# Multi-head graph attention with ELU, residual and layer normalisation

A Trainium2 kernel in raw Bass, and a series of changes to it. Each change is traced through the code, then its result is given.

For each batch the Tensor engine turns `x` into `xT`, projects it through `w_aug`, turns 128-row adjacency tiles, and multiplies 0/1 masks held as fp8 codes by `values` in `row_tile`, one unit per head and half of the rows. The Scalar engine evacuates PSUM and makes signs and exponentials, the Vector engine codes adjacency, builds masks and normalises, GpSimd scales values and finishes row sums, and the sync engine issues every DMA. The printed tables fit `NK`, `NI` and `UB` equal to 8, `NCH` and `NP` equal to 4 and `H` equal to 4, so a batch has 16 adjacency tiles and eight slots, each slot handling two tiles. Work on the next batch's `x` is spread over the slots by `x_pairs_at`, which compares a step with `NI * k + t - X_START`. Each engine runs its own program in order, and counting semaphores such as `adj_coded`, `adj_turned`, `x_kept` and `wh_kept` order the engines against one another.

## The inputs

The reference program's inputs, by name, type and shape:

~~~text
x: float32 [8, 2048, 256]
adj: int32 [8, 2048, 2048]
L0_gnn_W: float32 [256, 256]
L0_gnn_a_src: float32 [4, 64]
L0_gnn_a_dst: float32 [4, 64]
~~~

## The kernel

This version passes the check below.

~~~python
import numpy as np
import concourse.bass as bass
from concourse import mybir
from contextlib import ExitStack
F32, F16, BF16 = mybir.dt.float32, mybir.dt.float16, mybir.dt.bfloat16
F8, I32, U8 = mybir.dt.float8e4, mybir.dt.int32, mybir.dt.uint8
ALU, ACT, AX = mybir.AluOpType, mybir.ActivationFunctionType, mybir.AxisListType
ON_SCALAR = (4, 3, 3, 3)
def gat_resnorm(nc, x, adj, w, a_src, a_dst, out):
    B, N, D = x.shape
    H, F = a_src.shape
    P = 128
    NK = N // (2 * P)
    NJ = 2 * NK
    HALF = N // 2
    NI = HALF // P
    C = F + 1
    UB = 2 * H
    NCH = NK // 2
    NP = NI // 2
    DC = D // P
    WC = D + 2 * H
    SLOPE = 0.2
    ONE = 8
    BIG = float(2.0 ** 100)
    VSCALE = float(2.0 ** 14)
    TINY = float(2.0 ** -80)
    ONES = ONE * 0x01010101
    x_pairs = x.rearrange("b (k p e) d -> b k p e d", p=P, e=2)
    out_pairs = out.rearrange("b (k p e) d -> b k p e d", p=P, e=2)
    adj_tiles = adj.rearrange("b (t p) j -> (b t) p j", p=P)
    s_rows = nc.dram_tensor("s_rows", (B, H, N), F32).ap()
    ctx = ExitStack()
    with ctx:
        def sb(name, shape, dt):
            return ctx.enter_context(nc.sbuf_tensor(name, shape, dt))
        def pb(name, shape, dt):
            return ctx.enter_context(nc.psum_tensor(name, shape, dt))
        def sem(name):
            return ctx.enter_context(nc.semaphore(name))
        pos = sb("pos", [P, 2, NK, 2 * HALF], U8)
        neg = sb("neg", [P, 2, NK, 2 * HALF], U8)
        sign = sb("sign", [P, 2, 2, 2 * HALF], U8)
        adjT = sb("adjT", [P, 2, NK, 2 * HALF], U8)
        adj_in = sb("adj_in", [P, 2, N // 2], I32)
        adj_code = sb("adj_code", [P, 2, N], U8)
        values = sb("values", [P, H, NJ, 2, 2 * C], F16)
        wh = sb("wh", [P, NJ, H, C], F32)
        sd = sb("sd", [P, 2 * H, NK, 2], F32)
        s_bc = sb("s_bc", [P, 2, HALF], F32)
        x_in = sb("x_in", [P, 2, 2, D], F32)
        xT = sb("xT", [P, 2, DC, P], F32)
        w_aug = sb("w_aug", [P, DC, WC], F32)
        sums = sb("sums", [P, 2, 2, 2, 2 * C], F32)
        part = sb("part", [P, 2, 2, C], F32)
        row = sb("row", [P, NI, C], F32)
        heads = sb("heads", [P, 2, NI, H * F], F32)
        resid = sb("resid", [P, 2, 2, D], F32)
        expo = sb("expo", [P, 2, D], F32)
        scaled = sb("scaled", [P, NK, C], F32)
        wh_sum = sb("wh_sum", [P, 2, H, F], F32)
        mean_w = sb("mean_w", [P, P], F32)
        id32 = sb("id32", [P, P], F32)
        id16 = sb("id16", [P, P], BF16)
        ones = sb("ones", [P, NJ * H], F32)
        neg_d = sb("neg_d", [P, H, NK, 2], F32)
        big_d = sb("big_d", [P, H, NK, 2], F32)
        shifted = sb("shifted", [P, H, NJ], F32)
        above = sb("above", [P, 3, H, NJ], F32)
        edge = sb("edge", [P, 2, H, NJ], F32)
        edge_n = sb("edge_n", [P, 2, H, NJ], F32)
        alpha_next = sb("alpha_next", [P, 2, H, NJ], F32)
        alpha = sb("alpha", [P, 2, H, NJ], F32)
        fold_next = sb("fold_next", [P, H, C], F32)
        fold = sb("fold", [P, H, C], F32)
        small = sb("small", [P, 64], F32)
        top, top_all = small[:, 0:H + 1], small[:, 5:5 + H + 1]
        w_top = small[:, 10:14]
        recip, recip_w = small[:, 14:14 + NI], small[:, 22:22 + NI]
        stats = small[:, 30:42].rearrange("p (t n) -> p t n", t=2)
        moments = small[:, 42:46].rearrange("p (t n) -> p t n", t=2)
        var_eps, rstd, minus_half = small[:, 46:48], small[:, 48:50], small[:, 50:52]
        sT = x_in[0:H * NK, 0, 0, :].rearrange("p (n e) -> p n e", e=2)
        a_bc = values[:, 0, :, :, :].rearrange("p a b c -> p (a b c)").bitcast(F32)[:, 0:2 * H * F]
        a_prod = values[:, 1, :, :, :].rearrange("p a b c -> p (a b c)").bitcast(F32)[:, 0:H * F]
        acc = pb("acc", [P, 4, 512], F32)
        adj_ps = pb("adj_ps", [P, NK, P], BF16)
        wh_ps = pb("wh_ps", [P, 2, 512], F32)
        x_ps = pb("x_ps", [P, 512], F32)
        xT_ps = x_ps[:, :].rearrange("p (e c n) -> p e c n", e=2, c=DC)
        sT_ps = wh_ps[0:H * NK, 0, 0:2 * P].rearrange("p (e n) -> p e n", e=2)
        waits_passed = sem("waits_passed")
        w_loaded = sem("w_loaded")
        x_loaded = [sem(f"x_loaded{i}") for i in range(2)]
        s_loaded = [sem(f"s_loaded{i}") for i in range(2)]
        resid_loaded = [sem(f"resid_loaded{i}") for i in range(2)]
        adj_loaded = [sem(f"adj_loaded{i}") for i in range(2)]
        s_stored = sem("s_stored")
        out_stored = [sem(f"out_stored{i}") for i in range(2)]
        consts_made = sem("consts_made")
        waug_made = sem("waug_made")
        adj_coded = sem("adj_coded")
        adj_turned = sem("adj_turned")
        adj_kept = sem("adj_kept")
        x_turned = sem("x_turned")
        x_kept = sem("x_kept")
        wh_made = sem("wh_made")
        wh_kept = sem("wh_kept")
        s_turned = sem("s_turned")
        s_kept = sem("s_kept")
        d_flipped = sem("d_flipped")
        big_made = sem("big_made")
        scalar_signs = sem("scalar_signs")
        vector_signs = sem("vector_signs")
        masks_made = sem("masks_made")
        sums_made = sem("sums_made")
        sums_kept = sem("sums_kept")
        sums_read = sem("sums_read")
        part_steps = sem("part_steps")
        recip_made = sem("recip_made")
        heads_made = sem("heads_made")
        values_scaled = sem("values_scaled")
        highs_made = sem("highs_made")
        values_made = sem("values_made")
        tops_made = sem("tops_made")
        tops_shared = sem("tops_shared")
        factor_steps = sem("factor_steps")
        exps_made = sem("exps_made")
        wh_added = sem("wh_added")
        mean_made = sem("mean_made")
        fold_made = sem("fold_made")
        latched = sem("latched")
        wtop_latched = sem("wtop_latched")
        elu_exp = sem("elu_exp")
        norm_steps = sem("norm_steps")
        rstd_made = sem("rstd_made")
        out_made = sem("out_made")
        NCONST = 9
        LEAD = 2
        NF = 9
        NS = 7
        NADD = NJ // 2 - 1
        def wait(eng, s, value):
            if not isinstance(value, int) or value > 0:
                eng.wait_ge(s, value)
        def apart(eng):
            eng.sem_inc(waits_passed, 1)
        def batches(eng, body):
            body(0, True, False)
            with eng.Fori(1, B - 1) as b:
                body(b, False, False)
            body(B - 1, False, True)
        X_START = NI * 2 + 2
        def x_step(q):
            return 3 * q
        def x_pairs_at(k, t, later):
            return [q for q in range(NK) if x_step(q) + later == NI * k + t - X_START]
        V_START = NCH * (UB - 2) + 2
        def value_step_at(b, k, c, first, last):
            if k < H:
                n = NCH * (UB + k) + c - V_START
                return None if first or n >= 4 * H else (b, n // 4, n % 4)
            n = NCH * k + c - V_START
            return None if last or n < 0 else (b + 1, n // 4, n % 4)
        X_LOADS = [(1, 1), (1, 3), (2, 1), (2, 2), (3, 0), (3, 2), (4, 0), (4, 1)]
        block = ctx.enter_context(nc.Block())
        @block.sync
        def _(sp):
            def load_x(b, q):
                wait(sp, x_turned, NK * b + q - 1)
                apart(sp)
                if q == 0:
                    wait(sp, s_stored, 16 * b)
                apart(sp)
                sp.dma_start(x_in[:, q % 2, :, :], x_pairs[b, q, :, :, :]).then_inc(x_loaded[q % 2], 16)
            def load_s(b, k):
                u = UB * b + k
                if k == 0:
                    wait(sp, s_stored, 16 * (b + 1))
                    apart(sp)
                wait(sp, scalar_signs, NCH * (u - 1))
                apart(sp)
                wait(sp, vector_signs, (4 * NCH - sum(ON_SCALAR)) * (u - 1))
                apart(sp)
                half, h = k // H, k % H
                sp.dma_start(s_bc[:, k % 2, :],
                             s_rows[b, h:h + 1, half * HALF:(half + 1) * HALF].to_broadcast([P, HALF])
                             ).then_inc(s_loaded[k % 2], 16)
            def store_s(b):
                wait(sp, s_kept, b + 1)
                apart(sp)
                sp.dma_start(s_rows[b, :, :].rearrange("h (k n) -> (h k) n", k=NK),
                             x_in[0:H * NK, 0, 0, :]).then_inc(s_stored, 16)
            def load_resid(b, k):
                wait(sp, out_stored[k % 2], 8 * (UB * b + k - k % 2))
                apart(sp)
                sp.dma_start(resid[:, k % 2, :, :], x_pairs[b, k, :, :, :]).then_inc(resid_loaded[k % 2], 16)
            def store_out(b, k):
                r = UB * b + k
                wait(sp, out_made, 2 * (r + 1))
                apart(sp)
                sp.dma_start(out_pairs[b, k, :, :, :], resid[:, k % 2, :, :]).then_inc(out_stored[k % 2], 16)
            for c in range(DC):
                sp.dma_start(w_aug[:, c, 0:D], w[c * P:(c + 1) * P, :]).then_inc(w_loaded, 16)
            for i, a in enumerate((a_src, a_dst)):
                sp.dma_start(a_bc[:, i * H * F:(i + 1) * H * F],
                             a.rearrange("(o h) f -> o (h f)", o=1).to_broadcast([P, H * F])
                             ).then_inc(w_loaded, 16)
            def load_adj(n, i):
                wait(sp, adj_coded, 2 * (n - 1) + i + 1)
                apart(sp)
                sp.dma_start(adj_in[:, i, :], adj_tiles[n, :, i * (N // 2):(i + 1) * (N // 2)]
                             ).then_inc(adj_loaded[i], 16)
            for q in range(NK):
                load_x(0, q)
                load_adj(q, 0)
                load_adj(q, 1)
            for n in range(NI, NI + 4):
                load_adj(n, 0)
                load_adj(n, 1)
            store_s(0)
            load_s(0, 0)
            load_s(0, 1)
            load_adj(NI + 4, 0)
            def slot(b, k, first, last):
                if k < UB - 2:
                    load_s(b, k + 2)
                elif not last:
                    load_s(b + 1, k + 2 - UB)
                if not (first and k < 5):
                    store_out(b if k >= 5 else b - 1, (k - 5) % UB)
                if not (first and k < 3):
                    load_resid(b if k >= 3 else b - 1, (k - 3) % UB)
                for c in range(NCH):
                    n = 2 * k + NI + 4 + (c + 1) // 2
                    if not last or n < 2 * NI:
                        load_adj(2 * NI * b + n, (c + 1) % 2)
                    if not last and (k, c) in X_LOADS:
                        load_x(b + 1, X_LOADS.index((k, c)))
                if k == UB - 3 and not last:
                    store_s(b + 1)
            def body(b, first, last):
                for k in range(UB):
                    slot(b, k, first, last)
            batches(sp, body)
            for k in range(3, UB):
                store_out(B - 1, k)
                if k + 2 < UB and k >= 3:
                    load_resid(B - 1, k + 2)
            for i in range(2):
                sp.wait_ge(out_stored[i], 16 * UB * B // 2)
        @block.gpsimd
        def _(pool):
            def scale_values(b, h, i):
                g, t0 = i // 2, (i % 2) * NK
                step = 4 * (H * b + h) + i
                if i == 0:
                    wait(pool, factor_steps, NF * (b + 1))
                wait(pool, values_made, step)
                pool.tensor_tensor(scaled[:, :, :], wh[:, t0:t0 + NK, h, :],
                                   edge_n[:, g, h, t0:t0 + NK].unsqueeze(2).to_broadcast([P, NK, C]),
                                   ALU.mult).then_inc(values_scaled, 1)
            def low_values(b, h, i):
                g, t0 = i // 2, (i % 2) * NK
                step = 4 * (H * b + h) + i
                wait(pool, highs_made, step + 1)
                pool.tensor_tensor(values[:, h, t0:t0 + NK, g, C:2 * C], scaled[:, :, :],
                                   values[:, h, t0:t0 + NK, g, 0:C], ALU.subtract).then_inc(values_made, 1)
            def share_tops(b):
                wait(pool, tops_made, 2 * (b + 1))
                apart(pool)
                pool.partition_all_reduce(top_all[:, :], top[:, :], P, bass.bass_isa.ReduceOp.max
                                          ).then_inc(tops_shared, 1)
            def add_wh(b, adds):
                for i in adds:
                    a = wh[:, 0:2, :, 0:F] if i == 0 else wh_sum[:, :, :, :]
                    wait(pool, wh_kept, 2 * (NK * b + i + 2))
                    if i == 0:
                        wait(pool, mean_made, b)
                    wait(pool, wh_added, NADD * b + i)
                    pool.tensor_tensor(wh_sum[:, :, :, :], a, wh[:, 2 * i + 2:2 * i + 4, :, 0:F],
                                       ALU.add).then_inc(wh_added, 1)
            def latch(b):
                wait(pool, heads_made, UB * b)
                wait(pool, exps_made, 4 * (b + 1))
                wait(pool, fold_made, b + 1)
                wait(pool, part_steps, 3 * NP * UB * b)
                apart(pool)
                pool.tensor_scalar(alpha[:, :, :, :], alpha_next[:, :, :, :], 1.0, 0.0, ALU.mult, ALU.add
                                   ).then_inc(latched, 1)
                pool.tensor_scalar(fold[:, :, :], fold_next[:, :, :], 1.0, 0.0, ALU.mult, ALU.add
                                   ).then_inc(latched, 1)
                wait(pool, latched, 2 * (b + 1))
            def epilogue(b, k, c):
                half, h, i = k // H, k % H, c % 2
                m = NP * (UB * b + k) + c
                t0 = half * NI + 2 * c
                s = sums[:, i, :, :, :]
                wait(pool, sums_kept, m + 1)
                wait(pool, part_steps, 3 * m)
                pool.tensor_tensor(part[:, :, :, :], s[:, :, :, 0:C], s[:, :, :, C:2 * C], ALU.add
                                   ).then_inc(sums_read, 1)
                wait(pool, sums_read, m + 1)
                al = alpha[:, :, h, t0:t0 + 2].rearrange("p g t -> p t g").unsqueeze(3)
                pool.tensor_tensor(part[:, :, :, :], part[:, :, :, :], al.to_broadcast([P, 2, 2, C]),
                                   ALU.mult).then_inc(part_steps, 1)
                wait(pool, part_steps, 3 * m + 1)
                r = row[:, 2 * c:2 * c + 2, :]
                pool.tensor_tensor(r, part[:, :, 0, :], part[:, :, 1, :], ALU.add).then_inc(part_steps, 1)
                wait(pool, part_steps, 3 * m + 2)
                pool.tensor_tensor(r, r, fold[:, h, :].unsqueeze(1).to_broadcast([P, 2, C]), ALU.add
                                   ).then_inc(part_steps, 1)
            def finish_heads(b, k):
                half, h = k // H, k % H
                u = UB * b + k
                wait(pool, recip_made, 2 * (u + 1))
                wait(pool, out_made, 2 * (UB * b + half * H - H))
                pool.tensor_tensor(heads[:, half, :, h * F:(h + 1) * F], row[:, :, 0:F],
                                   recip_w[:, :].unsqueeze(2).to_broadcast([P, NI, F]), ALU.mult
                                   ).then_inc(heads_made, 1)
                wait(pool, heads_made, u + 1)
            def inv_std(b, k):
                r = UB * b + k
                wait(pool, norm_steps, NS * (r + 1))
                pool.tensor_tensor(rstd[:, :], var_eps[:, :], minus_half[:, :], ALU.pow).then_inc(rstd_made, 1)
            for ident in (id32, id16):
                pool.memset(ident[:, :], 0.0).then_inc(consts_made, 1)
            pool.memset(mean_w[:, :], TINY / N).then_inc(consts_made, 1)
            pool.memset(minus_half[:, :], -0.5).then_inc(consts_made, 1)
            pool.memset(ones[:, :], 1.0).then_inc(consts_made, 1)
            pool.memset(fold_next[:, :, :], TINY).then_inc(consts_made, 1)
            pool.memset(wh[:, :, :, F:C], 1.0).then_inc(consts_made, 1)
            pool.wait_ge(consts_made, NCONST - 2)
            for ident in (id32, id16):
                pool.affine_select(out=ident[:, :], in_=ident[:, :], compare_op=ALU.not_equal, fill=1.0, base=0,
                                   pattern=[[-1, P]], channel_multiplier=1).then_inc(consts_made, 1)
            add_wh(0, range(NADD))
            share_tops(0)
            for h in range(H):
                for i in range(4):
                    scale_values(0, h, i)
                    low_values(0, h, i)
            def slot(b, k, first, last):
                if not (first and k == 0):
                    finish_heads(b if k else b - 1, (k - 1) % UB)
                if k == 0:
                    latch(b)
                for c in range(NP):
                    v = value_step_at(b, k, c, first, last)
                    if v:
                        scale_values(*v)
                    if k == UB - 3 and c == 3 and not last:
                        share_tops(b + 1)
                    epilogue(b, k, c)
                    if v:
                        low_values(*v)
                    if not last:
                        adds = {(4, 0): (0, 1, 2), (5, 0): (3, 4), (5, 3): (5,), (6, 0): (6,)}.get((k, c), ())
                        add_wh(b + 1, adds)
                if not (first and k < 4):
                    inv_std(b if k >= 4 else b - 1, (k - 4) % UB)
            def body(b, first, last):
                for k in range(UB):
                    slot(b, k, first, last)
            batches(pool, body)
            finish_heads(B - 1, UB - 1)
            for k in range(4, UB):
                inv_std(B - 1, k)
        @block.scalar
        def _(act):
            def keep_xT(b, q):
                wait(act, x_turned, NK * b + q + 1)
                wait(act, wh_made, NK * b + q)
                act.activation(xT[:, :, :, :], xT_ps, ACT.Copy).then_inc(x_kept, 1)
            def keep_wh(b, q):
                wait(act, wh_made, NK * b + q + 1)
                if q == 0:
                    wait(act, values_made, 4 * H * b)
                    wait(act, wh_added, NADD * b)
                    wait(act, factor_steps, NF * b)
                    wait(act, d_flipped, b)
                    wait(act, s_turned, b)
                act.activation(wh[:, 2 * q:2 * q + 2, :, 0:F],
                               wh_ps[:, :, 0:D].rearrange("p e (h f) -> p e h f", h=H), ACT.Copy
                               ).then_inc(wh_kept, 1)
                act.activation(sd[:, :, q, :], wh_ps[:, :, D:WC].rearrange("p e c -> p c e"), ACT.Copy
                               ).then_inc(wh_kept, 1)
            def factor_exps(b):
                def f(n):
                    wait(act, factor_steps, NF * b + n)
                wait(act, latched, 2 * b)
                f(4)
                act.activation(edge[:, 0, :, :], shifted[:, :, :], ACT.Exp).then_inc(exps_made, 1)
                act.activation(edge[:, 1, :, :], shifted[:, :, :], ACT.Exp, scale=SLOPE).then_inc(exps_made, 1)
                f(7)
                act.activation(alpha_next[:, 0, :, :], above[:, 1, :, :], ACT.Exp, scale=1 - SLOPE
                               ).then_inc(exps_made, 1)
                act.activation(alpha_next[:, 1, :, :], above[:, 2, :, :], ACT.Exp, scale=SLOPE - 1
                               ).then_inc(exps_made, 1)
            def make_big(b):
                wait(act, wh_kept, 2 * NK * (b + 1))
                wait(act, scalar_signs, NCH * UB * b)
                act.activation(big_d[:, :, :, :], sd[:, H:2 * H, :, :], ACT.Copy, scale=BIG).then_inc(big_made, 1)
                wait(act, big_made, b + 1)
            def signs(b, k, c):
                h = k % H
                m = NCH * (UB * b + k) + c
                if c == 0:
                    wait(act, s_loaded[k % 2], 8 * (UB * b + k - k % 2) + 16)
                wait(act, masks_made, 2 * (m - 1))
                apart(act)
                for i in range(ON_SCALAR[c]):
                    kk, e = i // 2, i % 2
                    a = act.activation(sign[:, c % 2, kk, e:2 * HALF:2].bitcast(F8), s_bc[:, k % 2, :], ACT.Relu,
                                       bias=big_d[:, h, 2 * c + kk, e:e + 1], scale=BIG, saturate=False)
                a.then_inc(scalar_signs, 1)
            def keep_sums(b, k, c):
                m = NP * (UB * b + k) + c
                bank = (2 * c) % 4
                wait(act, sums_made, m + 1)
                wait(act, sums_read, m - 1)
                act.activation(sums[:, c % 2, :, :, :].rearrange("p t g n -> p t (g n)"),
                               acc[:, bank:bank + 2, 0:4 * C], ACT.Copy).then_inc(sums_kept, 1)
            def elu_part(b, k):
                half, c, r = k // H, k % H, UB * b + k
                wait(act, heads_made, UB * b + (half + 1) * H)
                wait(act, norm_steps, NS * (r - 1) + 2)
                act.activation(expo[:, :, :], heads[:, half, 2 * c:2 * c + 2, :], ACT.Exp).then_inc(elu_exp, 1)
            def high_values(b, h, i):
                g, t0 = i // 2, (i % 2) * NK
                step = 4 * (H * b + h) + i
                wait(act, values_scaled, step + 1)
                if i == 0:
                    wait(act, sums_made, NP * (UB * b - H + h + 1))
                act.activation(values[:, h, t0:t0 + NK, g, 0:C], scaled[:, :, :], ACT.Copy).then_inc(highs_made, 1)
            for q in range(NK):
                keep_xT(0, q)
                keep_wh(0, q)
            make_big(0)
            factor_exps(0)
            for h in range(H):
                for i in range(4):
                    high_values(0, h, i)
                signs(0, 0, h)
            for c in range(LEAD):
                signs(0, 1, c)
            def slot(b, k, first, last):
                for c in range(NCH):
                    if not last:
                        for t in (2 * c, 2 * c + 1):
                            for q in x_pairs_at(k, t, 4):
                                keep_wh(b + 1, q)
                            for q in x_pairs_at(k, t, 1):
                                keep_xT(b + 1, q)
                    ahead = k + 1 + (c + LEAD) // NCH
                    if ahead == UB and c + LEAD == NCH and not last:
                        make_big(b + 1)
                    if ahead < UB:
                        signs(b, ahead, (c + LEAD) % NCH)
                    elif not last:
                        signs(b + 1, ahead - UB, (c + LEAD) % NCH)
                    v = value_step_at(b, k, c, first, last)
                    if v:
                        high_values(*v)
                    keep_sums(b, k, c)
                    if c == 0 and k == UB - 2 and not last:
                        factor_exps(b + 1)
                    if c == 2 and not (first and k < 4):
                        elu_part(b if k >= 4 else b - 1, (k - 4) % UB)
            def body(b, first, last):
                for k in range(UB):
                    slot(b, k, first, last)
            batches(act, body)
            for k in range(4, UB):
                elu_part(B - 1, k)
        @block.vector
        def _(dve):
            def code_adj(n, i, half):
                wait(dve, adj_loaded[half], 16 * (n + 1))
                if half == 0:
                    wait(dve, adj_turned, n - 1)
                dve.tensor_scalar(adj_code[:, i, half * (N // 2):(half + 1) * (N // 2)], adj_in[:, half, :],
                                  0.0, float(ONE - 1), ALU.is_gt, ALU.add).then_inc(adj_coded, 1)
            def keep_adj(n, g, half, t):
                wait(dve, adj_turned, n + 1)
                wait(dve, masks_made, 2 * NCH * H * (g - 1))
                dve.tensor_copy(adjT[:, half, :, 2 * t * P:2 * (t + 1) * P].bitcast(I32),
                                adj_ps[:, :, :].bitcast(I32)).then_inc(adj_kept, 1)
            def keep_s(b):
                wait(dve, s_turned, b + 1)
                wait(dve, x_turned, NK * (b + 1))
                dve.tensor_copy(sT.rearrange("p n e -> p e n"), sT_ps).then_inc(s_kept, 1)
            def tops(b):
                wait(dve, wh_kept, 2 * NK * (b + 1))
                wait(dve, tops_shared, b)
                dve.tensor_reduce(top[:, 0:H], sd[:, H:2 * H, :, :], AX.XY, ALU.max).then_inc(tops_made, 1)
                dve.tensor_reduce(top[:, H:H + 1], wh[:, :, :, 0:F], AX.XYZ, ALU.max,
                                  apply_absolute_value=True).then_inc(tops_made, 1)
            def factors(b):
                n = [0]
                def step(ins):
                    n[0] += 1
                    ins.then_inc(factor_steps, 1)
                    wait(dve, factor_steps, NF * b + n[0])
                s = sd[:, 0:H, :, :].rearrange("p h k e -> p h (k e)")
                d = sd[:, H:2 * H, :, :].rearrange("p h k e -> p h (k e)")
                D_bc = top_all[:, 0:H].unsqueeze(2).to_broadcast([P, H, NJ])
                wait(dve, tops_shared, b + 1)
                wait(dve, wtop_latched, b)
                step(dve.tensor_scalar(w_top[:, 0:1], top_all[:, H:H + 1], 1e-30, None, ALU.max))
                step(dve.reciprocal(w_top[:, 1:2], w_top[:, 0:1]))
                step(dve.tensor_scalar(w_top[:, 2:3], w_top[:, 1:2], VSCALE, None, ALU.mult))
                step(dve.tensor_tensor(shifted[:, :, :], d, D_bc, ALU.subtract))
                step(dve.tensor_tensor(above[:, 0, :, :], s, D_bc, ALU.add))
                step(dve.tensor_scalar(above[:, 1, :, :], above[:, 0, :, :], 0.0, None, ALU.min))
                step(dve.tensor_scalar(above[:, 2, :, :], above[:, 0, :, :], 0.0, None, ALU.max))
            def factors_end(b):
                dve.tensor_scalar(wh[:, :, :, F], ones[:, :].rearrange("p (j h) -> p j h", h=H), w_top[:, 0:1], None,
                                  ALU.mult).then_inc(factor_steps, 1)
                wait(dve, exps_made, 4 * b + 2)
                wait(dve, values_made, 4 * H * b)
                dve.tensor_scalar(edge_n[:, :, :, :], edge[:, :, :, :], w_top[:, 2:3], None, ALU.mult
                                  ).then_inc(factor_steps, 1)
            def make_fold(b):
                wait(dve, mean_made, b + 1)
                wait(dve, latched, 2 * b)
                dve.tensor_scalar(fold_next[:, :, 0:F], wh_ps[:, 1, 0:H * F].rearrange("p (h f) -> p h f", h=H),
                                  w_top[:, 1:2], None, ALU.mult).then_inc(fold_made, 1)
            def flip_d(b):
                wait(dve, vector_signs, (4 * NCH - sum(ON_SCALAR)) * UB * b)
                dve.tensor_scalar(neg_d[:, :, :, :], sd[:, H:2 * H, :, :], -1.0, None, ALU.mult
                                  ).then_inc(d_flipped, 1)
                wait(dve, d_flipped, b + 1)
            def signs(b, k, c):
                h = k % H
                m = NCH * (UB * b + k) + c
                if c == 0:
                    wait(dve, s_loaded[k % 2], 8 * (UB * b + k - k % 2) + 16)
                for i in range(ON_SCALAR[c], 4):
                    kk, e = i // 2, i % 2
                    wait(dve, masks_made, 2 * (m - 1))
                    dve.tensor_scalar(sign[:, c % 2, kk, e:2 * HALF:2], s_bc[:, k % 2, :],
                                      neg_d[:, h, 2 * c + kk, e:e + 1], float(ONE), ALU.is_gt, ALU.mult
                                      ).then_inc(vector_signs, 1)
            def masks(b, k, c):
                half, u = k // H, UB * b + k
                m = NCH * u + c
                per_unit = 4 * NCH - sum(ON_SCALAR)
                if c == 0:
                    wait(dve, adj_kept, NI * (2 * b + half + 1))
                    wait(dve, sums_made, NP * (u - 1))
                wait(dve, scalar_signs, m + 1)
                wait(dve, vector_signs, per_unit * u + sum(4 - n for n in ON_SCALAR[0:c + 1]))
                def words(t):
                    return t.rearrange("p k n -> p (k n)").bitcast(I32)
                sg = words(sign[:, c % 2, :, :])
                ad = words(adjT[:, half, 2 * c:2 * c + 2, :])
                dve.tensor_tensor(words(pos[:, k % 2, 2 * c:2 * c + 2, :]), sg, ad, ALU.bitwise_and
                                  ).then_inc(masks_made, 1)
                dve.scalar_tensor_tensor(words(neg[:, k % 2, 2 * c:2 * c + 2, :]), sg, ONES, ad,
                                         ALU.bitwise_xor, ALU.bitwise_and).then_inc(masks_made, 1)
            def make_recip(b, k):
                u = UB * b + k
                wait(dve, part_steps, 3 * NP * (u + 1))
                wait(dve, heads_made, u)
                dve.reciprocal(recip[:, :], row[:, :, F]).then_inc(recip_made, 1)
                wait(dve, recip_made, 2 * u + 1)
                dve.tensor_scalar(recip_w[:, :], recip[:, :], w_top[:, 3:4], None, ALU.mult).then_inc(recip_made, 1)
            def latch_top(b):
                wait(dve, factor_steps, NF * b + 1)
                wait(dve, recip_made, 2 * UB * b)
                dve.tensor_copy(w_top[:, 3:4], w_top[:, 0:1]).then_inc(wtop_latched, 1)
                wait(dve, wtop_latched, b + 1)
            def norm_start(b, k):
                half, c, i, r = k // H, k % H, k % 2, UB * b + k
                n = [0]
                def step(ins):
                    n[0] += 1
                    ins.then_inc(norm_steps, 1)
                wait(dve, elu_exp, r + 1)
                wait(dve, resid_loaded[i], 8 * (UB * b + k - i) + 16)
                res = resid[:, i, :, :]
                step(dve.scalar_tensor_tensor(expo[:, :, :], expo[:, :, :], 1.0, res, ALU.min, ALU.add))
                wait(dve, norm_steps, NS * r + 1)
                step(dve.scalar_tensor_tensor(res, heads[:, half, 2 * c:2 * c + 2, :], 0.0, expo[:, :, :],
                                              ALU.max, ALU.add))
                wait(dve, norm_steps, NS * r + 2)
                for t in range(2):
                    step(dve.bn_stats(stats[:, t, :], resid[:, i, t, :]))
                wait(dve, norm_steps, NS * r + 4)
                apart(dve)
                for t in range(2):
                    step(dve.bn_aggr(moments[:, t, :], stats[:, t, :]))
                wait(dve, norm_steps, NS * r + 6)
                wait(dve, rstd_made, r)
                step(dve.tensor_scalar(var_eps[:, :], moments[:, :, 1], 1e-5, None, ALU.add))
            def norm_end(b, k):
                i, r = k % 2, UB * b + k
                wait(dve, rstd_made, r + 1)
                for t in range(2):
                    dve.tensor_scalar(resid[:, i, t, :], resid[:, i, t, :], moments[:, t, 0:1], rstd[:, t:t + 1],
                                      ALU.subtract, ALU.mult).then_inc(out_made, 1)
                wait(dve, out_made, 2 * (r + 1))
            dve.wait_ge(w_loaded, 16 * (DC + 2))
            done = 0
            for c in range(DC):
                for i in range(2):
                    wait(dve, waug_made, done)
                    dve.tensor_tensor(a_prod, w_aug[:, c, 0:D], a_bc[:, i * D:(i + 1) * D], ALU.mult
                                      ).then_inc(waug_made, 1)
                    dve.wait_ge(waug_made, done + 1)
                    dve.tensor_reduce(w_aug[:, c, D + i * H:D + (i + 1) * H],
                                      a_prod.rearrange("p (h f) -> p h f", h=H), AX.X, ALU.add
                                      ).then_inc(waug_made, 1)
                    done += 2
            for n in range(NI):
                code_adj(n, n % 2, 0)
                code_adj(n, n % 2, 1)
                if n:
                    keep_adj(n - 1, 0, 0, n - 1)
            keep_adj(NI - 1, 0, 0, NI - 1)
            for n in range(NI, NI + 2):
                code_adj(n, n % 2, 0)
                code_adj(n, n % 2, 1)
            for n in range(NI, NI + 2):
                keep_adj(n, 1, 1, n - NI)
                code_adj(n + 2, n % 2, 0)
                if n == NI:
                    code_adj(n + 2, n % 2, 1)
            keep_s(0)
            tops(0)
            flip_d(0)
            factors(0)
            factors_end(0)
            make_fold(0)
            for c in range(NCH):
                signs(0, 0, c)
                masks(0, 0, c)
            def slot(b, k, first, last):
                more = not (last and k == UB - 1)
                nb, nk = (b, k + 1) if k < UB - 1 else (b + 1, 0)
                turn = not last or k < H - 1
                code = not last or k < H - 2
                n0 = 2 * NI * b + 2 * k + NI + 2
                g = 2 * nb + nk // H + 1
                half, t0 = (nk // H + 1) % 2, 2 * (nk % H)
                if k == UB - 1 and more:
                    flip_d(nb)
                for c in range(NCH):
                    if more:
                        signs(nb, nk, c)
                        masks(nb, nk, c)
                    if c == 0 and not (first and k == 0):
                        make_recip(b if k else b - 1, (k - 1) % UB)
                    if c == 0 and k == 0:
                        latch_top(b)
                    if c == 0 and not (first and k < 5):
                        norm_end(b if k >= 5 else b - 1, (k - 5) % UB)
                    if c == 1 and turn:
                        keep_adj(n0, g, half, t0)
                    if c == 3 and not (first and k < 4):
                        norm_start(b if k >= 4 else b - 1, (k - 4) % UB)
                    if c == 3 and turn:
                        keep_adj(n0 + 1, g, half, t0 + 1)
                    if c == 0 and turn:
                        code_adj(n0 + 1, 1, 1)
                    elif c and code:
                        code_adj(n0 + 2 + c // 3, c // 3, int(c == 2))
                    if k == UB - 3 and c == 2 and not last:
                        keep_s(b + 1)
                        tops(b + 1)
                    if k == UB - 2 and not last:
                        if c == 0:
                            factors(b + 1)
                        if c == 1:
                            factors_end(b + 1)
                        if c == 3:
                            make_fold(b + 1)
            def body(b, first, last):
                for k in range(UB):
                    slot(b, k, first, last)
            batches(dve, body)
            make_recip(B - 1, UB - 1)
            norm_end(B - 1, 3)
            for k in range(4, UB):
                norm_start(B - 1, k)
                norm_end(B - 1, k)
        @block.tensor
        def _(pe):
            def turn_adj(n, i):
                wait(pe, adj_coded, 2 * (n + 1))
                wait(pe, adj_kept, n)
                for kk in range(NK):
                    t = pe.transpose(adj_ps[:, kk, :],
                                     adj_code[:, i, 2 * P * kk:2 * P * (kk + 1)].bitcast(BF16), id16[:, :])
                t.then_inc(adj_turned, 1)
            def turn_x(b, q):
                wait(pe, x_loaded[q % 2], 16 * (NK // 2 * b + q // 2 + 1))
                wait(pe, x_kept, NK * b + q)
                for e in range(2):
                    for c in range(DC):
                        t = pe.transpose(xT_ps[:, e, c, :], x_in[:, q % 2, e, c * P:(c + 1) * P], id32[:, :])
                t.then_inc(x_turned, 1)
            def project(b, q):
                wait(pe, x_kept, NK * b + q + 1)
                wait(pe, wh_kept, 2 * (NK * b + q))
                if q == 0:
                    wait(pe, fold_made, b)
                for e in range(2):
                    for c in range(DC):
                        t = pe.matmul(wh_ps[:, e, 0:WC], xT[:, e, c, :], w_aug[:, c, :],
                                      start=(c == 0), stop=(c == DC - 1))
                t.then_inc(wh_made, 1)
            def turn_s(b):
                wait(pe, wh_kept, 2 * NK * (b + 1))
                for e in range(2):
                    t = pe.transpose(sT_ps[:, e, :], sd[:, 0:H, :, e].rearrange("p h k -> p (h k)"), id32[:, :])
                t.then_inc(s_turned, 1)
            def mean(b):
                wait(pe, wh_added, NADD * (b + 1))
                for t in range(2):
                    m = pe.matmul(wh_ps[:, 1, 0:H * F], mean_w[:, :], wh_sum[:, t, :, :].rearrange("p h f -> p (h f)"),
                                  start=(t == 0), stop=(t == 1))
                m.then_inc(mean_made, 1)
            def row_tile(b, k, t):
                h = k % H
                m = NP * (UB * b + k) + t // 2
                if t == 0:
                    wait(pe, masks_made, 2 * NCH * (UB * b + k + 1))
                    wait(pe, values_made, 4 * (H * b + h + 1))
                if t % 2 == 0:
                    wait(pe, sums_kept, m - 1)
                    apart(pe)
                for g, mask in enumerate((pos, neg)):
                    rows = mask[:, k % 2, :, :].rearrange("p k (q n r e) -> p k q r e n", n=P, r=2, e=2)
                    for j in range(NJ):
                        i = pe.matmul(acc[:, t % 4, 2 * C * g:2 * C * (g + 1)],
                                      rows[:, j // 2, t // 2, t % 2, j % 2, :].bitcast(F8),
                                      values[:, h, j, g, :], start=(j == 0), stop=(j == NJ - 1))
                if t % 2:
                    i.then_inc(sums_made, 1)
            pe.wait_ge(consts_made, NCONST)
            pe.wait_ge(waug_made, 4 * DC)
            for q in range(NK):
                turn_x(0, q)
                project(0, q)
                turn_adj(q, q % 2)
            for n in range(NI, NI + 2):
                turn_adj(n, n % 2)
            turn_s(0)
            mean(0)
            def slot(b, k, first, last):
                for t in range(NI):
                    if not last:
                        for q in x_pairs_at(k, t, 3):
                            project(b + 1, q)
                        for q in x_pairs_at(k, t, 0):
                            turn_x(b + 1, q)
                    if t == 5 and k == UB - 3 and not last:
                        turn_s(b + 1)
                    if t == 3 and k == UB - 2 and not last:
                        mean(b + 1)
                    row_tile(b, k, t)
                    if t in (2, 5) and (not last or k < H - 1):
                        n = 2 * NI * b + 2 * k + NI + 2 + (t == 5)
                        turn_adj(n, int(t == 5))
            def body(b, first, last):
                for k in range(UB):
                    slot(b, k, first, last)
            batches(pe, body)
_INS = ['x', 'adj', 'L0_gnn_W', 'L0_gnn_a_src', 'L0_gnn_a_dst']
def kernel(**inputs):
    import numpy as _np
    import concourse.bacc as _bacc
    from concourse import mybir as _mybir
    from concourse.bass_utils import run_bass_kernel_spmd as _run
    nc = _bacc.Bacc("TRN2", target_bir_lowering=False, num_devices=1, dynamic_dma_scratch_size=2048)
    arrays, args = {}, []
    for name in _INS:
        a = _np.ascontiguousarray(inputs[name])
        arrays[f"in_{name}_dram"] = a
        args.append(nc.dram_tensor(f"in_{name}_dram", a.shape, _mybir.dt.from_np(a.dtype), kind="ExternalInput").ap())
    shape = inputs['x'].shape
    args.append(nc.dram_tensor("out_0_dram", shape, _mybir.dt.float32, kind="ExternalOutput").ap())
    gat_resnorm(nc, *args)
    r = _run(nc, [arrays], core_ids=[0])
    return r.results[0]["out_0_dram"]
~~~

## The check

Each version is built for the chip and then run in the instruction-level simulator with its race detector on. The run must end, and the outputs must be finite and agree with the reference within bounds. A version can fail by a data race (a PSUM bank conflict among them), a semaphore race, a deadlock, NaN or inf, wrong values, a read of memory that it has not written, or a refusal by the build. The simulator fills memory that was never written with NaN and refuses most reads of bytes that still belong to an earlier tile.

## Change 1, to the kernel above

~~~diff
--- before.py
+++ after.py
@@ -222,6 +222,7 @@
             load_s(0, 0)
             load_s(0, 1)
             load_adj(NI + 4, 0)
+            load_adj(NI + 4, 1)
             def slot(b, k, first, last):
                 if k < UB - 2:
                     load_s(b, k + 2)
~~~

The sync engine's prologue gains one more call, `load_adj(NI + 4, 1)`, while the loads issued in `slot` stay as printed. Two things are to be checked: whether each half of each adjacency tile is loaded into `adj_in` exactly once, so that `adj_loaded[1]` names the tile that `code_adj` takes, and whether the `adj_coded` count that the added load awaits is reached without anything the sync engine issues later.

In `slot(0, 0)` the sync engine computes `n = 2 * k + NI + 4 + (c + 1) // 2` and calls `load_adj(2 * NI * b + n, (c + 1) % 2)`; for `c = 0` that is tile 12, half 1. The added prologue call is also tile 12, half 1. Both write `adj_in[:, 1, :]`, and both await `adj_coded` at 2 * 11 + 1 + 1 = 24. Between them stands only `load_s(0, 2)`, which waits on sign counts; nothing in between awaits `adj_loaded[1]` at 16 * 13 = 208. The Trainium skill's page on DMA says that a shared queue does not order two DMAs' writes. The two writes are therefore unordered.

The awaited 24th coding is `code_adj(n0 + 1, 1, 1)` in the Vector engine's first slot, after 23 in its prologue. Its inputs were all issued earlier, so the second place holds.

The duplicates carry equal bytes, but a chip would still be harmed: `adj_loaded[1]` then runs 16 ahead, and tile 13's half 1 can be coded before it lands. That coding stands in the Vector engine's next slot, so the double write is met first, a data race on `adj_in`.

Verdict: it fails with a data race.

Result: the version failed with a data race.

~~~text
RaceCondition: Single-core race (core 0)
WRITE(adj_in) without proper synchronization with prior op WRITE(adj_in) that updates adj_loaded1 to 208, but this WRITE only waited on adj_loaded1 >= 192. Both are SDMA packets (numbered per (queue, engine) ring, over the whole run, in the order their producers registered them): prior is packets on HWDGE queue of SP (qSPDynamicHW) engines 0,1,2,3,4,5,6,7,8,9,10,11,12,13,14,15 (#40 on engine 0); current is packets on HWDGE queue of SP (qSPDynamicHW) engines 0,1,2,3,4,5,6,7,8,9,10,11,12,13,14,15 (#42 on engine 0): same ring (engine 0), but no packet from #40 up to (not including) #42 carries DM [cut]
[cut]
~~~

## Change 2, to the kernel above

~~~diff
--- before.py
+++ after.py
@@ -625,8 +625,7 @@
             for n in range(NI, NI + 2):
                 keep_adj(n, 1, 1, n - NI)
                 code_adj(n + 2, n % 2, 0)
-                if n == NI:
-                    code_adj(n + 2, n % 2, 1)
+                code_adj(n + 2, n % 2, 1)
             keep_s(0)
             tops(0)
             flip_d(0)
~~~

The Vector prologue now calls `code_adj(n + 2, n % 2, 1)` in both passes of its loop instead of only when `n == NI`. Two things are to be checked: whether each half of each tile is coded exactly once across prologue and `slot`, so that `adj_coded` counts match their waits, and whether every write of `adj_code[:, 1]` is ordered against the `turn_adj` that reads it.

The prologue codes tiles 0 to 9 in both halves, 20 increments, and its last loop now adds both halves of tiles 10 and 11, which brings `adj_coded` to 24. In `slot(0, 0)`, `n0` is 10, and chunk 0 calls `code_adj(n0 + 1, 1, 1)`: tile 11, half 1, a second time. On the sync engine `load_adj` for tile 12, half 1, awaits 24, which the prologue now reaches. That DMA writes `adj_in[:, 1, :]` and moves `adj_loaded[1]` from 192 to 208. The repeated coding reads the same bytes and awaits only 16 * (11 + 1) = 192, which tile 11's load supplied. No line orders this read against the write in flight.

A half-1 coding has no `adj_turned` wait and relies on the half-0 coding before it. The repeat's write of `adj_code[:, 1]` is still ordered, because `turn_adj(11, 1)` also awaits `adj_kept` 11, which the `keep_adj` of tile 10 supplies in chunk 1, after the repeat in the Vector program. The repeat does put `adj_coded` one ahead, so `load_adj` for tile 13, half 0, which awaits 25, can overwrite tile 12's half 0 before it is coded, a second fault. That load needs the repeat to have finished, so the data race on `adj_in` at the repeat's own read is met first.

Verdict: it fails with a data race.

Result: the version failed with a data race.

~~~text
RaceCondition: Single-core race (core 0)
READ(adj_in) without proper synchronization with prior op WRITE(adj_in) that updates adj_loaded1 to 208, but this READ only waited on adj_loaded1 >= 192. The prior op is SDMA packets on HWDGE queue of SP (qSPDynamicHW) engines 0,1,2,3,4,5,6,7,8,9,10,11,12,13,14,15 (#41 on engine 0).
Prior Instruction I-177 :  SP DMACopy out=[dt.int32@adj_in_set+1024:[[2048, 128], [1, 1024]]] in=[dt.int32@in_adj_dram_set+3146752:[[2048, 128], [1, 1024]]] queue=qSPDynamicHW mode=Copy oob_is_err=True cce_op=AluOpType.bypass single_packet=False ant_dge_precooked=True  update:S[adj_loaded1]+=16
[cut]
~~~

## Change 3, to the kernel above

This one passes the check and is taken as given; later changes start from it.

~~~diff
--- before.py
+++ after.py
@@ -150,9 +150,10 @@
             with eng.Fori(1, B - 1) as b:
                 body(b, False, False)
             body(B - 1, False, True)
-        X_START = NI * 2 + 2
+        X_START = NI * 2 + NI // 2
+        X_STEPS = 3 * NI
         def x_step(q):
-            return 3 * q
+            return q * (X_STEPS - 4) // (NK - 1)
         def x_pairs_at(k, t, later):
             return [q for q in range(NK) if x_step(q) + later == NI * k + t - X_START]
         V_START = NCH * (UB - 2) + 2
@@ -162,7 +163,6 @@
                 return None if first or n >= 4 * H else (b, n // 4, n % 4)
             n = NCH * k + c - V_START
             return None if last or n < 0 else (b + 1, n // 4, n % 4)
-        X_LOADS = [(1, 1), (1, 3), (2, 1), (2, 2), (3, 0), (3, 2), (4, 0), (4, 1)]
         block = ctx.enter_context(nc.Block())
         @block.sync
         def _(sp):
@@ -222,6 +222,7 @@
             load_s(0, 0)
             load_s(0, 1)
             load_adj(NI + 4, 0)
+            load_adj(NI + 4, 1)
             def slot(b, k, first, last):
                 if k < UB - 2:
                     load_s(b, k + 2)
@@ -231,12 +232,14 @@
                     store_out(b if k >= 5 else b - 1, (k - 5) % UB)
                 if not (first and k < 3):
                     load_resid(b if k >= 3 else b - 1, (k - 3) % UB)
-                for c in range(NCH):
-                    n = 2 * k + NI + 4 + (c + 1) // 2
-                    if not last or n < 2 * NI:
-                        load_adj(2 * NI * b + n, (c + 1) % 2)
-                    if not last and (k, c) in X_LOADS:
-                        load_x(b + 1, X_LOADS.index((k, c)))
+                for i in range(4):
+                    n = 2 * NI * b + 2 * k + NI + 5 + i // 2
+                    if not last or 2 * NI * (B - 1) + 2 * k + NI + 5 + i // 2 < 2 * NI * B:
+                        load_adj(n, i % 2)
+                    if not last and i % 2:
+                        for q in {(1, 1): (0,), (1, 3): (1,), (2, 3): (2, 3), (3, 1): (4,),
+                                  (3, 3): (5,), (4, 1): (6, 7)}.get((k, i), ()):
+                            load_x(b + 1, q)
                 if k == UB - 3 and not last:
                     store_s(b + 1)
             def body(b, first, last):
@@ -446,12 +449,6 @@
                 signs(0, 1, c)
             def slot(b, k, first, last):
                 for c in range(NCH):
-                    if not last:
-                        for t in (2 * c, 2 * c + 1):
-                            for q in x_pairs_at(k, t, 4):
-                                keep_wh(b + 1, q)
-                            for q in x_pairs_at(k, t, 1):
-                                keep_xT(b + 1, q)
                     ahead = k + 1 + (c + LEAD) // NCH
                     if ahead == UB and c + LEAD == NCH and not last:
                         make_big(b + 1)
@@ -459,6 +456,12 @@
                         signs(b, ahead, (c + LEAD) % NCH)
                     elif not last:
                         signs(b + 1, ahead - UB, (c + LEAD) % NCH)
+                    if not last:
+                        for t in (2 * c, 2 * c + 1):
+                            for q in x_pairs_at(k, t, 3):
+                                keep_wh(b + 1, q)
+                            for q in x_pairs_at(k, t, 1):
+                                keep_xT(b + 1, q)
                     v = value_step_at(b, k, c, first, last)
                     if v:
                         high_values(*v)
@@ -625,8 +628,7 @@
             for n in range(NI, NI + 2):
                 keep_adj(n, 1, 1, n - NI)
                 code_adj(n + 2, n % 2, 0)
-                if n == NI:
-                    code_adj(n + 2, n % 2, 1)
+                code_adj(n + 2, n % 2, 1)
             keep_s(0)
             tops(0)
             flip_d(0)
@@ -662,10 +664,8 @@
                         norm_start(b if k >= 4 else b - 1, (k - 4) % UB)
                     if c == 3 and turn:
                         keep_adj(n0 + 1, g, half, t0 + 1)
-                    if c == 0 and turn:
-                        code_adj(n0 + 1, 1, 1)
-                    elif c and code:
-                        code_adj(n0 + 2 + c // 3, c // 3, int(c == 2))
+                    if code:
+                        code_adj(n0 + 2 + c // 2, c // 2, c % 2)
                     if k == UB - 3 and c == 2 and not last:
                         keep_s(b + 1)
                         tops(b + 1)
@@ -752,7 +752,7 @@
             def slot(b, k, first, last):
                 for t in range(NI):
                     if not last:
-                        for q in x_pairs_at(k, t, 3):
+                        for q in x_pairs_at(k, t, 2):
                             project(b + 1, q)
                         for q in x_pairs_at(k, t, 0):
                             turn_x(b + 1, q)
~~~

## Change 4, on top of change 3

~~~diff
--- before.py
+++ after.py
@@ -150,10 +150,9 @@
             with eng.Fori(1, B - 1) as b:
                 body(b, False, False)
             body(B - 1, False, True)
-        X_START = NI * 2 + NI // 2
-        X_STEPS = 3 * NI
+        X_START = NI * 2 + 2
         def x_step(q):
-            return q * (X_STEPS - 4) // (NK - 1)
+            return 3 * q
         def x_pairs_at(k, t, later):
             return [q for q in range(NK) if x_step(q) + later == NI * k + t - X_START]
         V_START = NCH * (UB - 2) + 2
~~~

`X_START` becomes `NI * 2 + 2` and `x_step(q)` becomes `3 * q`, so next-batch `x` work falls at other steps while the `load_x` table stays. Two things are to be checked: whether each `load_x(b + 1, q)` can be issued without the sync engine withholding work that earlier `turn_x` calls depend on, and whether the last `keep_wh(b + 1, q)` precedes its consumers, such as `turn_s(b + 1)`, without a circular wait.

`turn_x(b + 1, q)` now falls at steps 18, 21, 24, 27, 30, 33, 36, 39. Loads 0 and 1 are issued in slot 1. Loads 2 and 3 end the sync engine's slot 2, behind a `load_adj` whose awaited coding needs the turning at slot 2, `t = 5`; load 3 also needs `turn_x` 1, at that same step 21. Step 24, slot 3, `t = 0`, comes after both. Load 4 needs slot 3's turning at `t = 2` and serves `t = 6`. Load 5 needs the one at `t = 5` and serves slot 4, `t = 1`. Loads 6 and 7 need slot 4's `t = 2` and serve `t = 4` and `t = 7`. No load waits on a turning that waits for it.

The last `project` is at step 41 and the last `keep_wh` at step 42, chunk 1 of slot 5. Before it the Scalar engine needs `keep_sums` of chunk 0 and `signs(b, 6, 3)`, which awaits the Vector engine's chunk-1 masks. `turn_s(b + 1)` at `t = 5`, `tops(b + 1)` in chunk 2 and `make_big(b + 1)` in slot 6 all stand later, so no circle forms. The first `keep_wh`, at step 21 in chunk 2 of slot 2, awaits `values_made` for the whole of batch `b`, whose last value step is no later than chunk 1 of that slot.

Verdict: it passes the check.

Result: the version passed the check.

## Change 5, on top of change 3

~~~diff
--- before.py
+++ after.py
@@ -628,7 +628,8 @@
             for n in range(NI, NI + 2):
                 keep_adj(n, 1, 1, n - NI)
                 code_adj(n + 2, n % 2, 0)
-                code_adj(n + 2, n % 2, 1)
+                if n == NI:
+                    code_adj(n + 2, n % 2, 1)
             keep_s(0)
             tops(0)
             flip_d(0)
~~~

The Vector prologue's `code_adj(n + 2, n % 2, 1)` is again made conditional on `n == NI`, while the codings in `slot` stay as they are. Two things are to be checked: whether half 1 of tile `NI + 3` is coded into `adj_code` before `turn_adj` reads it, and whether the `adj_coded` count awaited by `load_adj` means that the half of `adj_in` being overwritten has been read.

The prologue now ends at 23 codings, and `slot` starts at `n0 + 2` = 12, so no line codes tile 11, half 1. `turn_adj(11, 1)` awaits 24, which tile 12's half 0 supplies, and it turns tile 9's leftover bytes in that half. That is a fault in values, but outputs are compared only if the run ends.

`load_adj(n, i)` awaits `2 * (n - 1) + i + 1`, meant to name half `i` of tile `n - 1`. Every count now arrives one coding late. Tile 12's half 1 is loaded over a half that was never coded; later overwrites follow their reads, only later.

The lag closes a circle. In slot 2 the sync engine's load of tile 18, half 1, awaits 36, while Vector slot 2 ends at 23 + 12 = 35. The 36th coding, tile 18's half 0 in slot 3, awaits `adj_turned` 17, from `turn_adj(16, 0)` after `row_tile(0, 3, 2)`. At `t = 1` the Tensor engine already stands at `turn_x(1, 2)`, awaiting `x_loaded[0]` at 16 * 6 = 96 with 80 reached. `load_x(1, 2)` stands behind that `load_adj`: deadlock.

Verdict: it deadlocks.

Result: the version deadlocked.

~~~text
DeadlockException: Deadlock detected!
simulate(): machine quiescent with 7 timeline(s) still parked — deadlock:
  Core 0: PE waits for SP, SP waits for DVE, DVE waits for PE.
  The program has branches, so an instruction said to be still to come may never run.
  Core 0: PE is stuck at I-7814 (EventSemaphore, just before kernel.py:703): x_loaded0 (Sem102) is 80 and must be >= 96. SP I-236 (DMACopy, kernel.py:175) would add 16, but comes 4 instructions after I-231, where SP is stuck; 6 more instructions would add to it.
  Core 0: SP is stuck at I-231 (EventSemaphore, just before kernel.py:212): adj_coded (Sem115) is 35 and must be >= 36. DVE I-4793 (TensorScalarPtr, kernel.py:485) would add 1, but DVE is stuck at it; 59 more instructions would add to it.
[cut]
~~~

## Change 6, on top of change 3

~~~diff
--- before.py
+++ after.py
@@ -752,7 +752,7 @@
             def slot(b, k, first, last):
                 for t in range(NI):
                     if not last:
-                        for q in x_pairs_at(k, t, 2):
+                        for q in x_pairs_at(k, t, 3):
                             project(b + 1, q)
                         for q in x_pairs_at(k, t, 0):
                             turn_x(b + 1, q)
~~~

The Tensor engine now issues `project(b + 1, q)` three row-tile steps after `turn_x(b + 1, q)` instead of two. Two things are to be checked: whether `keep_wh(b + 1, q)`, placed at the same step, never awaits a `project` that stands behind a `row_tile` needing a later `keep_sums`, and whether `keep_xT(b + 1, q + 1)` overwrites `xT` only after `project(b + 1, q)` has read it.

`project(b + 1, q)` and `keep_wh(b + 1, q)` now share steps 23, 25, 28, 31, 34, 37, 40, 43. On the Scalar engine `keep_wh` stands in chunk `t // 2`, after the previous chunk's `keep_sums`. On the Tensor engine `project` stands before `row_tile(b, k, t)`, and the tiles ahead of it await `sums_kept` at `m - 1`, which is `keep_sums` two chunks back. At step 23, slot 2, `t = 7`, `row_tile(b, 2, 6)` needs chunk 1's `keep_sums`, issued before the Scalar engine enters chunk 3. `project` itself awaits `keep_xT(q)` two steps earlier and `keep_wh(q - 1)` at an earlier step.

`keep_xT(b + 1, q + 1)` awaits `wh_made` at `NK * (b + 1) + q + 1`, so `project(q)` has finished reading `xT`. From `q = 1` the spacing is 3, and that `keep_xT` comes a step after the `project`. For `q = 0` it shares step 23, where `project(0)` needs nothing of batch `b + 1` but `keep_xT(0)` from step 21. `turn_x` keeps its steps and stands behind the `project` of its step, so the loads are served as before the edit, and `turn_s(b + 1)` at step 45 follows the last `keep_wh`.

Verdict: it passes the check.

Result: the version passed the check.
